# A change to a kernel

A Trainium2 kernel in raw Bass. Each change is traced through the code before it is run; then its result is given, and at the end why.

## The inputs

The reference program's inputs, by name, type and shape:

~~~text
L0_attn_x: float32 [4, 1024, 128]
L0_attn_Wq: float32 [2, 128, 128]
L0_attn_Wk: float32 [128, 128]
L0_attn_Wv: float32 [128, 128]
L0_attn_Wo: float32 [128, 256]
L0_ffn_wg1: float32 [128, 32]
L0_ffn_bg1: float32 [32]
L0_ffn_wg2: float32 [32, 40]
L0_ffn_bg2: float32 [40]
L0_ffn_We: float32 [20, 128, 128]
L0_ffn_be: float32 [20, 128]
L1_attn_W_in: float32 [384, 128]
L1_attn_W_out: float32 [128, 128]
L1_attn_ln_g: float32 [128]
L1_attn_ln_b: float32 [128]
L1_ffn_w1: float32 [4, 128, 512]
L1_ffn_b1: float32 [4, 512]
L1_ffn_w2: float32 [4, 512, 128]
L1_ffn_b2: float32 [4, 128]
L1_ffn_wr: float32 [128, 4]
L1_ffn_br: float32 [4]
L2_attn_q_w: float32 [128, 128]
L2_attn_q_b: float32 [128]
L2_attn_k_w: float32 [128, 128]
L2_attn_k_b: float32 [128]
L2_attn_v_w: float32 [128, 128]
L2_attn_v_b: float32 [128]
L2_attn_out_w: float32 [128, 128]
L2_attn_out_b: float32 [128]
L2_attn_rel_emb: float32 [32, 16]
L2_attn_grep_w: float32 [8, 8]
L2_attn_grep_b: float32 [8]
L2_attn_grep_a: float32 [16]
L2_ffn_w_q: float32 [2048, 128]
L2_ffn_keys: float32 [8, 32, 2, 128]
L2_ffn_expert_down: float32 [1024, 128]
L2_ffn_expert_up: float32 [1024, 128]
L2_ffn_norm_w: float32 [128]
L3_attn_A: float32 [64, 64]
L3_attn_Bm: float32 [128, 64]
L3_attn_W_imp: float32 [128, 64]
L3_attn_W_router: float32 [64, 128]
L3_attn_compress: float32 [64, 128, 128]
L3_attn_K: float32 [4096, 128]
L3_attn_V: float32 [4096, 128]
L3_ffn_gate_w: float32 [8, 128]
L3_ffn_expert_bias: float32 [8]
L3_ffn_w_up: float32 [8, 176, 128]
L3_ffn_w_down: float32 [8, 128, 176]
L3_ffn_shared_w_up: float32 [176, 128]
L3_ffn_shared_w_down: float32 [128, 176]
~~~

## The kernel

This version passes the check below. Parts that the changes do not touch are left out, as marked.

~~~python
from contextlib import ExitStack
import concourse.bass as bass
from concourse import mybir
import numpy as np
F32 = mybir.dt.float32
BF16 = mybir.dt.bfloat16
U32 = mybir.dt.uint32
ALU = mybir.AluOpType
ACT = mybir.ActivationFunctionType
AX = mybir.AxisListType
P = 128
B = 4
# ... lines 13 to 16 left out
PER_HALF = HALF // P
# ... lines 18 to 20 left out
        self.sem, self.per, self.unit, self.ahead = room.sem(name), per, unit, int(ahead)
# ... lines 22 to 62 left out
class Steps:
    def __init__(self, eng, sem):
        self.eng, self.sem, self.n = eng, sem, 0
    def do(self, instruction):
        self.n += 1
        return instruction.then_inc(self.sem, 1)
# ... lines 69 to 71 left out
    def link(self, instruction):
        self.do(instruction)
        self.settle()
# ... lines 75 to 90 left out
    def sb(self, name, shape, dtype=F32):
        return self.ctx.enter_context(self.nc.sbuf_tensor(f"{self.stage}_{name}", shape, dtype))
    def psum(self, name, shape, dtype=F32):
        return self.ctx.enter_context(self.nc.psum_tensor(f"{self.stage}_{name}", shape, dtype))
    def sem(self, name):
        sem = self.nc.alloc_semaphore(f"{self.stage}_{name}")
        self.sems.append(sem)
        return sem
# ... lines 99 to 106 left out
        self.c, self.at = c, {n: room.sb(n, list(c[n].shape)) for n in c}
# ... lines 108 to 141 left out
def rsqrt_on_pool(steps, pool, out, value, plus_eps, eps, power):
    steps.link(pool.tensor_tensor(plus_eps, value, eps, ALU.add))
    return pool.tensor_tensor(out, plus_eps, power, ALU.pow)
# ... lines 145 to 152 left out
def causal_attention_stage(nc, x_in, x_out, c, next_weights, next_x):
    HEADS = 2
    UNITS = TILES
    PAIRS = [(u + 2) // 2 for u in range(UNITS)]
    with ExitStack() as ctx:
# ... lines 158 to 164 left out
        power = m.sb("power", [P, 1]); eps = m.sb("eps", [P, 1])
# ... lines 166 to 178 left out
        plus_eps = m.sb("plus_eps", [P, 2]); rstd = m.sb("rstd", [P, 2])
# ... lines 180 to 183 left out
        consts = m.event("consts", 0, 16); tables_in = m.event("tables_in", 0, 16); built = m.sem("built"); passed = m.sem("passed")
# ... lines 185 to 197 left out
        moments_ready = m.event("moments_ready", UNITS)
        rstd_ready = m.event("rstd_ready", UNITS)
        y_ready = m.event("y_ready", 1)
# ... lines 201 to 206 left out
        def _(sp):
# ... lines 208 to 213 left out
            def next_batch(b, following):
# ... lines 215 to 218 left out
                sp.wait_ge(y_ready.sem, y_ready.value(b, 1))
# ... lines 220 to 231 left out
        def _(pool):
            steps = Steps(pool, pool_steps)
            pool.memset(power[:], -0.5).then_inc(built, 1)
            pool.memset(eps[:], LN_EPS).then_inc(built, 1)
            pool.wait_ge(consts.sem, 16 * len(loads))
            pool.tensor_copy(ident_b[:], ident[:]).then_inc(built, 1)
            pool.tensor_copy(mask_b[:], mask_f[:]).then_inc(built, 1)
            pool.wait_ge(built, 4)
            with pool.Fori(0, B) as b:
# ... lines 241 to 247 left out
                for u in range(UNITS):
                    s = u % 2
                    pool.wait_ge(moments_ready.sem, moments_ready.value(b, u + 1))
                    rsqrt_on_pool(steps, pool, rstd[:, s:s + 1], moments[:, s, 1:2],
                                                plus_eps[:, s:s + 1], eps[:], power[:]).then_inc(rstd_ready.sem, rstd_ready.unit)
                steps.restart()
        @block.scalar
        def _(act):
            with act.Fori(0, B) as b:
# ... lines 257 to 267 left out
                def exps(u):
                    s, keys = u % 2, (u + 1) * P
                    for h in range(HEADS):
                        act.wait_ge(maxed.sem, maxed.value(b, u * HEADS + h + 1))
                        act.activation(probs[:, s, h, 0:keys], scores[:, h, 0:keys], ACT.Exp,
                                                bias=neg_max[:, s, h:h + 1],
# ... lines 274 to 289 left out
        def _(dve):
            steps = Steps(dve, dve_steps)
            dve.wait_ge(tables_in.sem, 16 * len(tables))
            with dve.Fori(0, B) as b:
# ... lines 294 to 316 left out
                def residual(u):
# ... lines 318 to 328 left out
                    norm_stats(steps, dve, r[:, s:s + 1, :], stats[:, :, :], moments[:, s:s + 1, :]).then_inc(moments_ready.sem, moments_ready.unit)
# ... lines 330 to 352 left out
                normalise(UNITS - 1).then_inc(y_ready.sem, y_ready.unit)
                steps.restart()
        @block.tensor
        def _(pe):
            pe.wait_ge(consts.sem, 16 * len(loads))
            pe.wait_ge(built, 4)
# ... lines 359 to 432 left out
def gated_experts_and_linear_attention_stage(nc, x_in, x_out, fetched, first_x, c, next_weights, next_x):
# ... lines 434 to 446 left out
    with ExitStack() as ctx:
        m = Room(ctx, nc, "ml")
        wg1, bg1, wg2, we, be, ident = (fetched.at[n] for n in ("wg1", "bg1", "wg2", "we", "be", "ident"))
        power = m.sb("power", [P, 2 * TILES]); eps = m.sb("eps", [P, PER_HALF]); eps_l2 = m.sb("eps_l2", [P, 2 * TILES])
# ... lines 451 to 458 left out
        moments = m.sb("moments", [P, 2, 2]); plus_eps = m.sb("plus_eps", [P, 2])
        rstd = m.sb("rstd", [P, 2])
# ... lines 461 to 466 left out
        minus_mean = m.sb("minus_mean", [P, 2]); mid_offset = m.sb("mid_offset", [P, 2, 2]); minus_one = m.sb("minus_one", [P, 2])
# ... lines 468 to 480 left out
        built = m.sem("built"); consts = m.sem("consts")
# ... lines 482 to 487 left out
        moments_ready, rstd_ready, mid_ready = (m.sem(n) for n in ("moments_ready", "rstd_ready", "mid_ready"))
        mid_moments_ready, mid_offset_ready, xn_ready, doubled, kv_ready, inv_ready = (
            m.sem(n) for n in ("mid_moments_ready", "mid_offset_ready", "xn_ready", "doubled", "kv_ready", "inv_ready"))
        w_sum_ready, r2_ready, moments2_ready, rstd2_ready, y_ready = (
            m.sem(n) for n in ("w_sum_ready", "r2_ready", "moments2_ready", "rstd2_ready", "y_ready"))
# ... lines 493 to 495 left out
        def after(eng, sem, count):
            if count > 0:
                eng.wait_ge(sem, count)
# ... lines 499 to 559 left out
        def half_of(g):
            return slice(g * PER_HALF, (g + 1) * PER_HALF)
# ... lines 562 to 592 left out
        def _(sp):
            def load(b):
                if b > 1:
                    sp.wait_ge(V.free.sem, taken_from_V("bias", (b - 1) * PER_BATCH - 1))
                sp.dma_start(x[b % 2][:], x_in[b]).then_inc(x_loaded[b % 2], 16)
            def store(b, g):
                sp.wait_ge(y_ready, b * HALVES + g + 1)
                sp.dma_start(x_out[b][:, half_of(g), :], y[:, g]).then_inc(stored[g], 16)
# ... lines 601 to 613 left out
        def _(pool):
            steps = Steps(pool, pool_steps)
            pool.memset(power[:], -0.5).then_inc(built, 1)
            pool.memset(eps[:], LN_EPS).then_inc(built, 1)
            pool.memset(eps_l2[:], EPS_L2).then_inc(built, 1)
            pool.memset(minus_one[:], -1.0).then_inc(built, 1)
            pool.wait_ge(built, 5)
# ... lines 621 to 628 left out
            def root(w):
                pool.wait_ge(moments_ready, w + 1)
                rsqrt_on_pool(steps, pool, rstd[:], moments[:, :, 1], plus_eps[:], eps[:, 0:2], power[:, 0:2]).then_inc(rstd_ready, 1)
            def mid_root(w):
# ... lines 633 to 638 left out
                pool.tensor_tensor(mid_offset[:, w % 2], minus_mean[:], mid_rstd[:, w % 2], ALU.mult).then_inc(mid_offset_ready, 1)
            def lengths(b, part):
# ... lines 641 to 645 left out
                rsqrt_on_pool(steps, pool, inv[:, b % 2, :, tiles], norms[:, b % 2, :, tiles], plus_eps_l2[:].rearrange(wide, a=2)[:, :, tiles],
                              eps_l2[:].rearrange(wide, a=2)[:, :, tiles], power[:].rearrange(wide, a=2)[:, :, tiles]).then_inc(inv_ready, 1)
            def root2(b, g):
                pool.wait_ge(moments2_ready, b * HALVES + g + 1)
                rsqrt_on_pool(steps, pool, rstd2[:, g], moments2[:, g, :, 1], plus_eps2[:, g], eps[:], power[:, 0:PER_HALF]).then_inc(rstd2_ready, 1)
# ... lines 651 to 670 left out
        def _(act):
# ... lines 672 to 676 left out
            def take_hT(b, g):
                act.wait_ge(A.full.sem, A.to_take(0))
                bank = A.take()
                act.activation(hT[0:H, b % 2, g * HALF:(g + 1) * HALF], bank[0:H, :], ACT.Gelu, bias=bg1[:]).then_inc(A.free.sem, 1)
# ... lines 681 to 698 left out
            def normalise_mid(w):
                b = w // PER_BATCH
                act.wait_ge(mid_offset_ready, w + 1)
                for i, t in enumerate(tiles_of(w)[1]):
                    ins = act.activation(xn[:, w % 2, i, :], mid[:, b % 2, t, :], ACT.Identity,
                                         bias=mid_offset[:, w % 2, i:i + 1], scale=mid_rstd[:, w % 2, i:i + 1])
# ... lines 705 to 710 left out
            def take_xnT(w):
# ... lines 712 to 715 left out
                act.activation(xnT[:, w % 2, :], bank[:, 0:2 * P], ACT.Identity, bias=shift[:], scale=gain[:]).then_inc(A.free.sem, 1)
# ... lines 717 to 766 left out
        def _(dve):
            steps = Steps(dve, dve_steps)
            dve.memset(hT[H:H + 1, :, :], 1.0).then_inc(built, 1)
            def route(b):
# ... lines 771 to 778 left out
                steps.do(dve.tensor_tensor(chosen[:], logits[:], spread(best[:, :, 1], 2, E), ALU.is_ge))
            def gate(b):
                dve.wait_ge(exps_ready, b + 1)
                steps.link(dve.tensor_reduce(total[:], exps[:], AX.X, ALU.add))
                steps.do(dve.reciprocal(inv_total[:], total[:]))
# ... lines 784 to 795 left out
            def add_outs(w, n):
# ... lines 797 to 799 left out
                for e in range(n * PER_FILL, (n + 1) * PER_FILL):
                    at = e % PER_FILL * P
                    for i, t in enumerate(tiles):
# ... lines 803 to 807 left out
                        elif n == VECTOR_FILLS[0]:
                            dve.wait_ge(V.free.sem, taken_from_V("bias", w))
# ... lines 810 to 814 left out
            def close(w):
# ... lines 816 to 820 left out
                norm_stats(steps, dve, r[:, w % 2], stats[:], moments[:]).then_inc(moments_ready, 1)
            def normalise(w):
                b, tiles = tiles_of(w)
                dve.wait_ge(rstd_ready, w + 1)
                norm_apply(dve, mid[:, b % 2, pair_of(w), :], r[:, w % 2], moments[:], rstd[:]).then_inc(mid_ready, 1)
# ... lines 826 to 833 left out
            def close_out(b, g):
# ... lines 835 to 838 left out
                after(dve, y_ready, (b - 1) * HALVES + g + 1 if b else 0)
# ... lines 840 to 852 left out
            def normalise_out(b, g):
                dve.wait_ge(rstd2_ready, b * HALVES + g + 1)
                after(dve, stored[g], 16 * b)
                norm_apply(dve, y[:, g], r2[:, g], moments2[:, g], rstd2[:, g]).then_inc(y_ready, 1)
            route(0)
            gate(0)
            for w in range(SLOTS):
                b, k = divmod(w, PER_BATCH)
# ... lines 861 to 890 left out
        def _(pe):
# ... lines 892 to 910 left out
            def route(b):
                if b == 0:
                    pe.wait_ge(built, 5)
# ... lines 914 to 975 left out
            for w in range(SLOTS):
                b, k = divmod(w, PER_BATCH)
# ... lines 978 to 1002 left out
def experts_and_across_batches_stage(nc, x_in, x_out, fetched, first_x, c, next_weights, next_x, next_w_sim):
# ... lines 1004 to 1012 left out
    UNITS = TILES
    WORK = UNITS * CHUNKS
    with ExitStack() as ctx:
# ... lines 1016 to 1019 left out
        power = m.sb("power", [P, S]); eps = m.sb("eps", [P, S])
        gelu_b1 = m.sb("gelu_b1", [P, CHUNKS, E])
        idle = m.sb("idle", [E, P]); offset = m.sb("offset", [E, P]); idle_all = m.sb("idle_all", [P, P])
# ... lines 1023 to 1027 left out
        r = m.sb("r", [P, S, P]); stats = m.sb("stats", [P, S, 6]); moments = m.sb("moments", [P, S, 2])
        plus_eps = m.sb("plus_eps", [P, S]); rstd = m.sb("rstd", [P, S])
        y1 = m.sb("y1", [P, S, P])
        w = m.sb("w", [P, COLS]); qw = m.sb("qw", [P, P]); bias = m.sb("bias", [P, COLS]); qb = m.sb("qb", [P, P])
# ... lines 1032 to 1047 left out
        consts = m.sem("consts"); built = m.sem("built"); cleared = m.sem("cleared")
# ... lines 1049 to 1054 left out
        shifted_ready, exps_ready, gates_ready, began, moments_ready, rstd_ready, y1_ready = (
            m.sem(n) for n in ("shifted_ready", "exps_ready", "gates_ready", "began", "moments_ready", "rstd_ready", "y1_ready"))
        base_ready, gate_ready, biased_ready, exps2_ready, probs_ready, weighed, context_ready = (
            m.sem(n) for n in ("base_ready", "gate_ready", "biased_ready", "exps2_ready", "probs_ready", "weighed", "context_ready"))
        moments2_ready, rstd2_ready, y_ready, handed_on = (
            m.sem(n) for n in ("moments2_ready", "rstd2_ready", "y_ready", "handed_on"))
        dve_steps, pool_steps = m.sem("dve_steps"), m.sem("pool_steps")
        loads = [(w[:, 0:3 * P], c["w"]), (qw[:], c["qw"]), (bias[:, 0:3 * P], c["bias"]), (qb[:], c["qb"]),
# ... lines 1063 to 1066 left out
        def after(eng, sem, count):
            if count > 0:
                eng.wait_ge(sem, count)
# ... lines 1070 to 1108 left out
        def _(sp):
# ... lines 1110 to 1114 left out
            def store(t):
                sp.wait_ge(y_ready, t + 1)
# ... lines 1117 to 1129 left out
        def _(pool):
            steps = Steps(pool, pool_steps)
            pool.memset(power[:], -0.5).then_inc(built, 1)
            pool.memset(eps[:], LN_EPS).then_inc(built, 1)
            pool.wait_ge(built, 2)
            pool.wait_ge(consts, 16 * len(loads))
            def root1(t):
                pool.wait_ge(moments_ready, t + 1)
                rsqrt_on_pool(steps, pool, rstd[:], moments[:, :, 1], plus_eps[:], eps[:], power[:]).then_inc(rstd_ready, 1)
# ... lines 1139 to 1143 left out
            def root2(t):
                pool.wait_ge(moments2_ready, t + 1)
                rsqrt_on_pool(steps, pool, rstd2[:], moments2[:, :, 1], plus_eps2[:], eps[:], power[:]).then_inc(rstd2_ready, 1)
# ... lines 1147 to 1154 left out
            def hand_on(t):
                pool.wait_ge(y_ready, t + 1)
# ... lines 1157 to 1170 left out
        def _(act):
# ... lines 1172 to 1176 left out
            def take_hidden(t, n):
                act.wait_ge(A.full.sem, A.to_take(0))
                bank = A.take()
                act.activation(hT[:, (t * CHUNKS + n) % (LAG + 1), :], bank[:], ACT.Gelu, bias=b1[:, n:n + 1]).then_inc(A.free.sem, 1)
# ... lines 1181 to 1228 left out
        def _(dve):
            steps = Steps(dve, dve_steps)
            def route(t):
# ... lines 1232 to 1236 left out
                for s in range(S):
                    steps.do(dve.max(best[:, s, :], logits[:, s, :]))
                steps.settle()
                dve.tensor_tensor(shifted[:], logits[:, :, 0:E], spread(best[:, :, 0], 2, E), ALU.subtract).then_inc(shifted_ready, 1)
                steps.do(dve.tensor_tensor(chosen[:], logits[:, :, 0:E], spread(best[:, :, 1], 2, E), ALU.is_ge))
            def gates_of(t):
# ... lines 1243 to 1246 left out
                steps.link(dve.reciprocal(inv_chosen[:], sum_chosen[:]))
# ... lines 1248 to 1271 left out
            def close1(t):
                dve.wait_ge(O.free.sem, taken_from_O(t, E - 1))
                norm_stats(steps, dve, r[:], stats[:], moments[:]).then_inc(moments_ready, 1)
            def normalise1(t):
                dve.wait_ge(rstd_ready, t + 1)
                after(dve, base_ready, t)
                norm_apply(dve, y1[:], r[:], moments[:], rstd[:]).then_inc(y1_ready, 1)
            def add_qkv_bias(t):
                if t == 0:
                    dve.wait_ge(w_ready, 1)
                for s in range(S):
                    dve.wait_ge(V.full.sem, V.to_take(0))
                    bank = V.take()
                    dve.tensor_tensor(qkv[:, s, :], bank[:, 0:COLS], bias[:], ALU.add).then_inc(V.free.sem, 1)
            def score(t):
                dve.wait_ge(V.free.sem, taken_from_V("qkv", t, S - 1))
                after(dve, context_ready, t)
                for i in range(S):
                    steps.do(dve.tensor_tensor(product[:, i, :].rearrange("p (j n) -> p j n", j=S),
# ... lines 1291 to 1294 left out
            def bias_scores(t):
                dve.wait_ge(gate_ready, t + 1)
                steps.link(dve.tensor_scalar(gate[:], gate[:], 1.0, None, ALU.add))
                steps.do(dve.reciprocal(ga[:], gate[:, :, :, 0]))
                steps.link(dve.reciprocal(gb[:], gate[:, :, :, 1]))
# ... lines 1300 to 1309 left out
            def probabilities(t):
                dve.wait_ge(exps2_ready, t + 1)
                steps.link(dve.tensor_reduce(total[:], probs[:].rearrange("p i j h -> p i h j"), AX.X, ALU.add))
                steps.link(dve.reciprocal(inv[:], total[:]))
# ... lines 1314 to 1321 left out
            def close2(t):
# ... lines 1323 to 1325 left out
                after(dve, y_ready, t)
# ... lines 1327 to 1329 left out
            def normalise2(t):
# ... lines 1331 to 1333 left out
                norm_apply(dve, y[:, t % 2], r2[:], moments2[:], rstd2[:]).then_inc(y_ready, 1)
            def add_idle():
# ... lines 1336 to 1339 left out
                dve.tensor_tensor(offset[:], b2[:], idle[:], ALU.subtract).then_inc(idle_ready, 1)
# ... lines 1341 to 1345 left out
            def prepare_blocks():
# ... lines 1347 to 1349 left out
                steps.do(dve.tensor_scalar(w[:, 0:P], w[:, 0:P], SCALE, None, ALU.mult))
                steps.do(dve.tensor_scalar(bias[:, 0:P], bias[:, 0:P], SCALE, None, ALU.mult))
                steps.do(dve.tensor_reduce(grep_b2[:], grep_b[:].rearrange("p (a e) -> p a e", a=2), AX.X, ALU.add))
            def prepare_gates():
# ... lines 1354 to 1358 left out
                dve.tensor_scalar(bias[:, G0:COLS], bank[:, 0:2 * HEADS], SCALE, None, ALU.mult).then_inc(V.free.sem, 1)
                dve.wait_ge(V.free.sem, taken_from_V("gates_b"))
                steps.settle()
                gate_bias = bias[:, G0:COLS].rearrange("p (h a) -> p h a", a=2)
                dve.tensor_tensor(gate_bias, gate_bias, spread(grep_b2[:], 1, HEADS), ALU.add).then_inc(w_ready, 1)
            steps.do(dve.memset(ones[:], 1.0))
            steps.do(dve.memset(logits[:], -3e38))
            steps.do(dve.memset(gelu_b1[:], 0.0))
# ... lines 1367 to 1412 left out
        def _(pe):
# ... lines 1414 to 1435 left out
            def output(t, n):
                e, k = divmod(n, PER_EXPERT)
# ... lines 1438 to 1454 left out
            def offsets(t):
# ... lines 1456 to 1458 left out
                for s in range(S):
                    ins = pe.matmul(bank[:, s * P:(s + 1) * P], gT[:, t % 2, s * P:(s + 1) * P], offset[:], start=True, stop=True)
# ... lines 1461 to 1495 left out
            def similarities():
# ... lines 1497 to 1500 left out
                for n in range(2 * KEY_HEADS):
                    for upper in range(2):
                        first = place_of_keys(*divmod(n, 2), upper)
# ... lines 1504 to 1508 left out
            for t in range(UNITS + 2):
                for n in range(CHUNKS):
# ... lines 1511 to 1540 left out
                    if LAG <= done < WORK + LAG:
                        output(*divmod(done - LAG, CHUNKS))
def product_keys_stage(nc, x_in, x_out, fetched, first_x, w_sim, next_weights, next_x):
# ... lines 1544 to 1554 left out
    ALL = B * TILES
    GROUPS = B * HALVES
    PER_FILL = HEADS
    BUILT = [(t, h) for t in range(ALL) for h in range(HEADS)]
# ... lines 1559 to 1562 left out
    with ExitStack() as ctx:
        m = Room(ctx, nc, "pk")
        down, up, gain, ident, corners = (fetched.at[n] for n in ("down", "up", "gain", "ident", "corners"))
        power = m.sb("power", [P, TILES]); eps = m.sb("eps", [P, TILES])
# ... lines 1567 to 1571 left out
        plus_eps = m.sb("plus_eps", [P, PER_HALF]); plus_eps_rms = m.sb("plus_eps_rms", [P, TILES])
# ... lines 1573 to 1582 left out
        moments = m.sb("moments", [P, PER_HALF, 2]); rstd = m.sb("rstd", [P, PER_HALF])
# ... lines 1584 to 1588 left out
        built = m.sem("built"); laid = m.sem("laid")
# ... lines 1590 to 1596 left out
        moments_ready, rstd_ready, y_ready = (m.sem(n) for n in ("moments_ready", "rstd_ready", "y_ready"))
        dve_steps, pool_steps = m.sem("dve_steps"), m.sem("pool_steps")
        def after(eng, sem, count):
            if count > 0:
                eng.wait_ge(sem, count)
        def gelus_beside(t):
            if t == 0:
                return []
            g, k = divmod(t + PER_HALF - 1, PER_HALF)
            return [(g, k * PER_TILE + i) for i in range(PER_TILE)] if g < GROUPS else []
        def fills_of_A():
# ... lines 1608 to 1611 left out
            for t in range(ALL):
                beside = [("gelu", g, ch) for g, ch in gelus_beside(t)]
                if t + 2 < ALL:
# ... lines 1615 to 1619 left out
                if t + 2 < ALL:
# ... lines 1621 to 1629 left out
        def half_of(g):
            return slice(g % HALVES * PER_HALF, (g % HALVES + 1) * PER_HALF)
# ... lines 1632 to 1636 left out
        def _(sp):
# ... lines 1638 to 1640 left out
            def store(g):
                sp.wait_ge(y_ready, g + 1)
                sp.dma_start(x_out[g // HALVES][:, half_of(g), :], y[:, g % 2]).then_inc(stored[g % 2], 16)
            load(1)
            next_weights.load(sp)
            for g in range(GROUPS):
                if g % HALVES == 1 and g // HALVES + 2 < B:
                    load(g // HALVES + 2)
                if g == GROUPS - 1:
# ... lines 1650 to 1653 left out
            for g in range(2):
                sp.wait_ge(stored[g], 16 * GROUPS // 2)
        @block.gpsimd
        def _(pool):
            steps = Steps(pool, pool_steps)
            pool.memset(power[:], -0.5).then_inc(built, 1)
            pool.memset(eps[:], LN_EPS).then_inc(built, 1)
            pool.memset(eps_rms[:], EPS).then_inc(built, 1)
            pool.wait_ge(built, 3)
            def norm(b):
                pool.wait_ge(squared, b + 1)
                rsqrt_on_pool(steps, pool, inv[:], mean_sq[:], plus_eps_rms[:], eps_rms[:], power[:]).then_inc(inv_ready, 1)
            def rsqrt(g):
                pool.wait_ge(moments_ready, g + 1)
                rsqrt_on_pool(steps, pool, rstd[:], moments[:, :, 1], plus_eps[:], eps[:, 0:PER_HALF],
                              power[:, 0:PER_HALF]).then_inc(rstd_ready, 1)
# ... lines 1670 to 1676 left out
            rsqrt(GROUPS - 1)
        @block.scalar
        def _(act):
# ... lines 1680 to 1740 left out
            for t in range(ALL):
                b, at = divmod(t, TILES)
                chained = t + 2 < ALL
# ... lines 1744 to 1762 left out
        def _(dve):
# ... lines 1764 to 1770 left out
            def tops_of(t, heads):
                dve.wait_ge(A.free.sem, taken_from_A("sims", t, 0))
                for h in heads:
                    for s in range(2):
                        steps.do(dve.max(tops[:, h, s, :], keys_of(sims[:, t % KEPT], h, s)))
# ... lines 1776 to 1783 left out
            def pairs_of(t):
                steps.settle()
                steps.do(dve.tensor_reduce(largest[:], tops[:].rearrange("p h s k -> p h (s k)"), AX.X, ALU.max,
                                           apply_absolute_value=True))
                steps.do(dve.tensor_tensor(pairs[:], spread(tops[:, :, 0, :], 3, TOP),
                                           spread(tops[:, :, 1, :], 2, TOP), ALU.add))
            def best_of(t):
                steps.settle()
                for h in range(HEADS):
                    steps.do(dve.max(best[:, h, :], pairs[:, h].rearrange("p a b -> p (a b)")))
# ... lines 1794 to 1805 left out
            def weigh(t):
                g, at = divmod(t, PER_HALF)
# ... lines 1808 to 1811 left out
            def finish(g):
                dve.wait_ge(up_full, g + 1)
                after(dve, rstd_ready, g)
                dve.tensor_tensor(r[:], to_dve[:].rearrange("p (t d) -> p t d", d=P),
                                  x[g // HALVES % 2][:, half_of(g), :], ALU.add).then_inc(up_free, 1)
                dve.wait_ge(up_free, g + 1)
                norm_stats(steps, dve, r[:], stats[:], moments[:]).then_inc(moments_ready, 1)
            def normalise(g):
                dve.wait_ge(rstd_ready, g + 1)
                after(dve, stored[g % 2], 16 * (g // 2))
                norm_apply(dve, y[:, g % 2], r[:], moments[:], rstd[:]).then_inc(y_ready, 1)
# ... lines 1823 to 1830 left out
            for t in range(ALL):
                b, at = divmod(t, TILES)
                more = t + 1 < ALL
                for h in range(HEADS):
# ... lines 1835 to 1837 left out
                    if t + 2 < ALL:
# ... lines 1839 to 1862 left out
            weigh(ALL - 1)
            finish(GROUPS - 1)
            normalise(GROUPS - 1)
            steps.restart()
        @block.tensor
        def _(pe):
# ... lines 1869 to 1877 left out
            def score(t):
                b, at = divmod(t, TILES)
# ... lines 1880 to 1882 left out
            def transpose_parts(t, s):
                pe.wait_ge(low_ready, t + 1)
                bank = claim_A()
                for n in range(PER_FILL):
                    h, c = divmod(s * PER_FILL + n, FILLS)
# ... lines 1888 to 1892 left out
            def project_down(numbers):
                for g, ch in numbers:
                    b, half = divmod(g, HALVES)
# ... lines 1896 to 1922 left out
            def project_up(t):
                g, i = divmod(t, PER_HALF)
# ... lines 1925 to 1942 left out
            for t in range(ALL):
                b, at = divmod(t, TILES)
                chained = t + 2 < ALL
# ... lines 1946 to 1964 left out
            pe.wait_ge(weighed_ready, ALL)
            project_up(ALL - 1)
def top_keys_stage(nc, x_in, x_out, fetched, first_x, c, next_weights, next_x):
# ... lines 1968 to 1975 left out
    ALL = B * TILES
    GROUPS = B * HALVES
    KEPT = 4
    SLOTS = 8
# ... lines 1980 to 1985 stand in the diff
        m = Room(ctx, nc, "tk")
        bmT, a_first, aT_first, w_imp, router, ident = (fetched.at[n] for n in ("bmT", "a", "aT", "w_imp", "router", "ident"))
        powers = [m.sb(f"powers{i}", [STATE, n, STATE]) for i, n in enumerate(RADIX)]; power_T = m.sb("power_T", [STATE, STATE])
        inputs = m.sb("inputs", [P, FIRST, STATE])
# ... lines 1990 to 1997 stand in the diff
        state = m.sb("state", [STATE, B]); state_wide = m.sb("state_wide", [STATE, HALVES, P])
        importance = m.sb("importance", [P, B, TILES]); imp = m.sb("imp", [P, B, TILES])
        pref_max = m.sb("pref_max", [P, B, TILES]); pref_sum = m.sb("pref_sum", [P, B, TILES])
        imp_max = m.sb("imp_max", [P, B]); imp_wide = m.sb("imp_wide", [P, B, P]); imp_sum = m.sb("imp_sum", [P, B])
# ... lines 2002 to 2011 left out
        total = m.sb("total", [P, 2 * TILES]); inv = m.sb("inv", [P, KEPT_R])
        r = m.sb("r", [P, KEPT_R, P]); stats = m.sb("stats", [P, KEPT_R, 6])
        moments = m.sb("moments", [P, KEPT_R, 2]); rstd = m.sb("rstd", [P, KEPT_R]); offset = m.sb("offset", [P, KEPT_R])
# ... lines 2015 to 2019 left out
        big = m.event("big", 0, 16); built = m.sem("built")
# ... lines 2021 to 2029 left out
        router_ready, importance_full = m.sem("router_ready"), m.sem("importance_full")
        chain_full, chain_ready, exp_ready = m.sem("chain_full"), m.sem("chain_ready"), m.sem("exp_ready")
        squeeze_full, squeeze_ready = m.sem("squeeze_full"), m.sem("squeeze_ready")
        S = m.ring("S", score_banks, 0)
# ... lines 2034 to 2040 stand in the diff
        def made_by(step):
            l, m = STEPS[step]
            new = [(l, i) for i in range(m + 1, 2 * m + 1)]
            if 2 * m < RADIX[l]:
# ... lines 2045 to 2050 left out
        def after(eng, sem, count):
            if count > 0:
                eng.wait_ge(sem, count)
# ... lines 2054 to 2058 left out
        def half_of(g):
            return slice(g % HALVES * PER_HALF, (g % HALVES + 1) * PER_HALF)
        block = m.begin()
        @block.sync
        def _(sp):
# ... lines 2064 to 2068 left out
            def load(g):
                sp.wait_ge(r_ready, (g + 1 - HALVES) * PER_HALF)
                sp.dma_start(x[:, half_of(g)], x_in[g // HALVES][:, half_of(g), :]).then_inc(x_again[g % HALVES], 16)
            def store(g):
                sp.wait_ge(y_ready, (g + 1) * PER_HALF)
                sp.dma_start(x_out[g // HALVES][:, half_of(g), :], y[:, half_of(g), :]).then_inc(stored[g % HALVES], 16)
            for g in range(HALVES, GROUPS + HALVES):
                if g < GROUPS:
                    load(g)
                if g == GROUPS + 1:
                    for i in range(HALVES):
                        sp.wait_ge(stored[i], 16 * (B - 1))
                    sp.dma_start(next_x.x[:], x_out[0]).then_inc(next_x.arrived, 16)
                store(g - HALVES)
            for i in range(HALVES):
                sp.wait_ge(stored[i], 16 * B)
        @block.gpsimd
# ... lines 2086 to 2102 stand in the diff
                after(pool, mixed, t + 1 - SLOTS)
                for k in range(TOP):
# ... lines 2105 to 2116 stand in the diff
                for g in range(HALVES):
                    act.wait_ge(X.full.sem, X.to_take(0))
                    bank = X.take()
                    act.activation(xT[:, b, g * HALF:(g + 1) * HALF], bank[:], ACT.Copy).then_inc(X.free.sem, 1)
# ... lines 2121 to 2143 left out
            def weigh(t):
# ... lines 2145 to 2148 left out
                act.activation(weight[:, slot, :], best[:, slot, :], ACT.Exp, bias=minus[:, slot, :],
                               accum_out=total[:, t % (2 * TILES):t % (2 * TILES) + 1]).then_inc(weight_ready, 1)
            def scale(t):
                slot = t % SLOTS
                act.wait_ge(weight_ready, t + 1)
                act.wait_ge(gathered[slot], 16 * TOP * (t // SLOTS + 1))
                for k in range(TOP):
# ... lines 2156 to 2161 stand in the diff
                if at == 0:
                    act.wait_ge(offset_ready, g + 1)
                    after(act, stored[g % HALVES], 16 * (g // HALVES))
                act.activation(y[:, t % TILES, :], r[:, own, :], ACT.Identity, bias=offset[:, own:own + 1],
                               scale=rstd[:, own:own + 1]).then_inc(y_ready, 1)
            for t in range(ALL):
                for ch in range(CHUNKS):
                    if ch == CHUNKS // 2 and t >= MIX_LAG:
                        scale(t - MIX_LAG)
                    if ch == CHUNKS - 1 and t >= NORM_LAG:
                        normalise(t - NORM_LAG)
                    act.wait_ge(S.full.sem, S.to_take(0))
                    bank = S.take()
# ... lines 2175 to 2180 stand in the diff
                    keep_q(t)
            weigh(ALL - 1)
# ... lines 2183 to 2188 stand in the diff
            steps = Steps(dve, dve_steps)
            steps.do(dve.memset(neuron_pair[:], 0.0))
            for l in range(len(RADIX)):
                steps.do(dve.tensor_copy(powers[l][:, 0, :], ident[0:STATE, 0:STATE]))
            for h in range(2):
                steps.do(dve.tensor_copy(both[:, h, :], ident[0:NEURONS, 0:NEURONS]))
# ... lines 2195 to 2214 left out
            def keep_chunks(group):
                dve.wait_ge(fold_full, group + 1)
                dve.tensor_copy(chunk[:, 2 * group:2 * group + 2, :],
                                to_dve[2 + group][0:STATE, 0:2 * CHUNKS_OF].rearrange("s (b c) -> s b c", b=2)).then_inc(fold_ready, 1)
# ... lines 2219 to 2254 left out
            steps.link(dve.reciprocal(pref_sum[:], pref_sum[:]))
# ... lines 2256 to 2266 left out
            steps.do(dve.reciprocal(imp_sum[:], to_dve[1][:, 0:B]))
# ... lines 2268 to 2271 left out
            steps.do(dve.tensor_tensor(neuron_two[:], to_dve[3][:, 0:B], imp_sum[:], ALU.mult))
            steps.link(dve.tensor_tensor(neuron_sum[:], to_dve[3][:, B:2 * B], imp_sum[:], ALU.mult))
            steps.link(dve.tensor_scalar(neuron_sum[:], neuron_sum[:], 1e-8, None, ALU.add))
            steps.link(dve.reciprocal(neuron_sum[:], neuron_sum[:]))
# ... lines 2276 to 2296 left out
            def close(t):
                g, at = divmod(t, PER_HALF)
                own = t % KEPT_R
# ... lines 2300 to 2302 left out
                dve.wait_ge(weight_ready, t + 1)
                after(dve, y_ready, t + 1 - KEPT_R)
                steps.link(dve.reciprocal(inv[:, own:own + 1], total[:, t % (2 * TILES):t % (2 * TILES) + 1]))
                dve.scalar_tensor_tensor(r[:, own, :], mix_banks[t % len(mix_banks)][:, 0:P], inv[:, own:own + 1],
                                         x[:, t % TILES, :], ALU.mult, ALU.add).then_inc(r_ready, 1)
# ... lines 2308 to 2320 stand in the diff
            pe.wait_ge(fetched.arrived.sem, fetched.all_in)
            def turn(b):
                if b == 0:
                    pe.wait_ge(first_x.arrived, 16)
                else:
# ... lines 2326 to 2354 left out
            def sum_chunks(group):
                pe.wait_ge(inputs_ready, 2)
                pe.wait_ge(X.free.sem, X.free.value(0, (group + 1) * 2 * HALVES))
                moving = xT[:, 2 * group:2 * group + 2, :].rearrange("p b (c j) -> p b c j", j=FIRST)
                out = to_dve[2 + group][0:STATE, 0:2 * CHUNKS_OF].rearrange("s (b c) -> s b c", b=2)
# ... lines 2360 to 2411 left out
                    ins = pe.matmul(importance_bank[:, b * TILES + t:b * TILES + t + 1], xT[:, b, t * P:(t + 1) * P], h_proj[:, b:b + 1],
                                    start=True, stop=True)
            ins.then_inc(importance_full, 1)
            pe.wait_ge(chain_ready, 1)
# ... lines 2416 to 2422 stand in the diff
                for t in range(TILES):
                    ins = pe.matmul(to_dve[2][0:NEURONS, b:b + 1], pref[:, b, t, :], share[:, b, t:t + 1], start=t == 0, stop=t == TILES - 1)
            ins.then_inc(chain_full, 1)
            pe.wait_ge(chain_ready, 5)
# ... lines 2427 to 2453 left out
            def mix(t):
                slot = t % SLOTS
                pe.wait_ge(scaled, t + 1)
                after(pe, r_ready, t + 1 - len(mix_banks))
# ... lines 2458 to 2461 left out
            for t in range(ALL):
                b, at = divmod(t, TILES)
# ... lines 2464 to 2478 left out
            for t in range(ALL - MIX_LAG, ALL):
                mix(t)
        X.close(); L.close(); CA.close(); CD.close()
def routed_experts_stage(nc, x_in, x_out, fetched, first_x):
# ... lines 2483 to 2486 left out
    UNITS = HALVES * PAIRS
    ALL = B * UNITS
# ... lines 2489 to 2492 left out
    with ExitStack() as ctx:
        m = Room(ctx, nc, "moe3")
        gate, bias, up32, up_tail32, down32, down_tail32, shared_up, shared_down, shared_down_tail, lay32, ident = (
            fetched.at[n] for n in ("gate", "bias", "up", "up_tail", "down", "down_tail", "shared_up", "shared_down", "shared_down_tail", "lay", "ident"))
# ... lines 2497 to 2500 left out
        power = m.sb("power", [P, PER_HALF]); eps = m.sb("eps", [P, PER_HALF]); plus_eps = m.sb("plus_eps", [P, PER_HALF])
# ... lines 2502 to 2510 left out
        moments = m.sb("moments", [P, PER_HALF, 2]); rstd = m.sb("rstd", [P, PER_HALF])
# ... lines 2512 to 2518 left out
        built, cast = m.sem("built"), m.sem("cast")
# ... lines 2520 to 2526 left out
        moments_ready, rstd_ready, y_ready = (m.sem(n) for n in ("moments_ready", "rstd_ready", "y_ready"))
# ... lines 2528 to 2530 left out
        def after(eng, sem, count):
            if count > 0:
                eng.wait_ge(sem, count)
        def fills_of_A():
            fills = [("xT", 0, g) for g in range(HALVES)] + [("shared", 0, n) for n in range(SHARED)]
            for unit in range(ALL):
                b, u = divmod(unit, UNITS)
# ... lines 2538 to 2548 left out
        def half_of(g):
            return slice(g * PER_HALF, (g + 1) * PER_HALF)
# ... lines 2551 to 2554 left out
        def _(sp):
# ... lines 2556 to 2558 left out
            def store(b, g):
                sp.wait_ge(y_ready, b * HALVES + g + 1)
                sp.dma_start(x_out[b][:, half_of(g), :], y[:, g]).then_inc(stored[g], 16)
# ... lines 2562 to 2571 left out
        def _(pool):
            steps = Steps(pool, pool_steps)
            pool.memset(power[:], -0.5).then_inc(built, 1)
            pool.memset(eps[:], LN_EPS).then_inc(built, 1)
            pool.wait_ge(built, 2)
# ... lines 2577 to 2580 left out
            def root(b, g):
                pool.wait_ge(moments_ready, b * HALVES + g + 1)
                rsqrt_on_pool(steps, pool, rstd[:], moments[:, :, 1], plus_eps[:], eps[:], power[:]).then_inc(rstd_ready, 1)
            for n in range(SHARED):
                square_shared(0, n)
            for b in range(B):
                if b > 0:
                    root(b - 1, 1)
# ... lines 2589 to 2591 left out
                root(b, 0)
            root(B - 1, 1)
        @block.scalar
        def _(act):
# ... lines 2596 to 2633 left out
            for unit in range(ALL):
                b, u = divmod(unit, UNITS)
# ... lines 2636 to 2653 left out
        def _(dve):
# ... lines 2655 to 2658 left out
            def score_of(b):
                dve.wait_ge(expo_ready, b + 1)
                steps.link(dve.tensor_scalar(expo[:], expo[:], 1.0, None, ALU.add))
                steps.link(dve.reciprocal(score[:], expo[:]))
                steps.link(dve.tensor_tensor(biased[:], score[:], spread(bias[:], 1, TILES), ALU.add))
                for t in range(TILES):
                    steps.do(dve.max(best[:, t, :], biased[:, t, :]))
# ... lines 2666 to 2671 left out
            def scale(unit):
                b, u = divmod(unit, UNITS)
# ... lines 2674 to 2688 left out
            def finish(b, g):
                half = b * HALVES + g
                dve.wait_ge(turned_full, half + 1)
                after(dve, y_ready, half)
                dve.tensor_tensor(r[:], turned[:].rearrange("p (t d) -> p t d", d=P), x[b % 3][:, half_of(g), :],
                                  ALU.add).then_inc(turned_free, 1)
                dve.wait_ge(turned_free, half + 1)
                norm_stats(steps, dve, r[:], stats[:], moments[:]).then_inc(moments_ready, 1)
            def normalise(b, g):
                dve.wait_ge(rstd_ready, b * HALVES + g + 1)
                after(dve, stored[g], 16 * b)
                norm_apply(dve, y[:, g], r[:], moments[:], rstd[:]).then_inc(y_ready, 1)
# ... lines 2701 to 2703 left out
            for unit in range(ALL):
                b, u = divmod(unit, UNITS)
                more = b + 1 < B
                if unit + 1 < ALL:
# ... lines 2708 to 2726 left out
        def _(pe):
# ... lines 2728 to 2744 left out
            def shared_hidden(b, n):
                g, tail = divmod(n, 2)
# ... lines 2747 to 2761 left out
            def widen(unit):
                b, u = divmod(unit, UNITS)
                g, pair = divmod(u, PAIRS)
# ... lines 2765 to 2784 left out
            def project_down(unit):
                g, pair = divmod(unit % UNITS, PAIRS)
# ... lines 2787 to 2810 left out
            for unit in range(ALL):
                b, u = divmod(unit, UNITS)
                more = b + 1 < B
                if unit + 1 < ALL:
# ... lines 2815 to 2836 left out
            for unit in range(ALL - DOWN_LAG, ALL):
# ... lines 2838 to 2894 left out
def arrays_across_batches(i):
# ... lines 2896 to 2900 left out
    return {
        "w": np.concatenate([i["L2_attn_q_w"].T, i["L2_attn_k_w"].T, i["L2_attn_v_w"].T], axis=1),
        "qw": i["L2_attn_q_w"],
        "bias": row(np.concatenate([i["L2_attn_q_b"], i["L2_attn_k_b"], i["L2_attn_v_b"]])),
# ... lines 2905 to 2934 left out
def arrays_routed_experts(i):
# ... lines 2936 to 2944 left out
    return {
        "gate": i["L3_ffn_gate_w"].T, "bias": on_every_partition(i["L3_ffn_expert_bias"]),
# ... lines 2947 to 3003 left out
~~~

## The check

Each version is built for the chip and then run in the instruction-level simulator with its race detector on. The run must end, and the outputs must be finite and agree with the reference within bounds. A version can fail by a data race, a semaphore race, a deadlock, NaN or inf, wrong values, a read of memory that it has not written, or a refusal by the build. The simulator fills memory that was never written with NaN and refuses most reads of bytes that still belong to an earlier tile. The race detector takes semaphore waits and drains, with what follows from them, as order. Queue order serves between TensorE's matmuls and transposes, except in the row-tile case below; on another engine it does not order a compute instruction's write after an earlier compute instruction's read, whatever the distance. It also counts as data races, when nothing orders them, two engines on one PSUM bank and 32-partition quadrant, reads included; two matmuls from different row tiles of one tiling mode into one bank and quadrant; and two Pool instructions in which different Q7 cores both read or both write the same 16 partitions, the cores being counted from each operand's start partition. A wait on an engine's compute instruction covers its earlier compute instructions. Most reads of SBUF or PSUM bytes last written under another tensor's name are refused, padding included.

## Change 1, to the kernel above

~~~diff
--- before.py
+++ after.py
@@ -1980,6 +1980,7 @@
     MIX_LAG = 6
     CLOSE_LAG = 5
     NORM_LAG = 3 * PER_HALF + 2
+    ROOT_LAG = 2 * PER_HALF + 2
     KEPT_R = 2 * PER_HALF
     SQRT_WIDTH = float(P) ** 0.5
     with ExitStack() as ctx:
@@ -1990,8 +1991,7 @@
         h_proj = m.sb("h_proj", [P, B])
         keys = m.sb("keys", [P, KEYS])
         ones = m.sb("ones", [P, P])
-        power = m.sb("power", [P, PER_HALF]); eps = m.sb("eps", [P, PER_HALF]); plus_eps = m.sb("plus_eps", [P, PER_HALF])
-        minus_one = m.sb("minus_one", [P, PER_HALF]); minus_mean = m.sb("minus_mean", [P, PER_HALF])
+        eps = m.sb("eps", [P, 1]); deviation = m.sb("deviation", [P, KEPT_R])
         x = first_x.x; xT = m.sb("xT", [P, B, T])
         values = m.sb("values", [P, SLOTS, TOP, P])
         chunk = m.sb("chunk", [STATE, B, CHUNKS_OF]); block_sum = m.sb("block_sum", [STATE, B, LATER])
@@ -2034,7 +2034,8 @@
         best_ready, minus_ready, index_ready, weight_ready, scaled, mixed = (
             m.sem(n) for n in ("best_ready", "minus_ready", "index_ready", "weight_ready", "scaled", "mixed"))
         gathered = [m.sem(f"gathered{i}") for i in range(SLOTS)]
-        r_ready, moments_ready, offset_ready, y_ready = (m.sem(n) for n in ("r_ready", "moments_ready", "offset_ready", "y_ready"))
+        r_ready, moments_ready, deviation_ready, offset_ready, y_ready = (
+            m.sem(n) for n in ("r_ready", "moments_ready", "deviation_ready", "offset_ready", "y_ready"))
         dve_steps, pool_steps = m.sem("dve_steps"), m.sem("pool_steps")
         big_loads = [(compress, c["compress"]), (keys[:], c["keys"])]
         STEPS = [(l, m) for l, radix in enumerate(RADIX) for m in (1, 2, 4, 8) if m < radix]
@@ -2086,17 +2087,8 @@
         def _(pool):
             steps = Steps(pool, pool_steps)
             pool.memset(ones[:], 1.0).then_inc(built, 1)
-            pool.memset(power[:], -0.5).then_inc(built, 1)
             pool.memset(eps[:], LN_EPS).then_inc(built, 1)
-            pool.memset(minus_one[:], -1.0).then_inc(built, 1)
-            pool.wait_ge(built, 4)
-            def root(g):
-                group = half_of(g)
-                pool.wait_ge(moments_ready, (g + 1) * PER_HALF)
-                after(pool, offset_ready, g)
-                steps.do(pool.tensor_tensor(minus_mean[:], moments[:, group, 0], minus_one[:], ALU.mult))
-                steps.link(rsqrt_on_pool(steps, pool, rstd[:, group], moments[:, group, 1], plus_eps[:], eps[:], power[:]))
-                pool.tensor_tensor(offset[:, group], minus_mean[:], rstd[:, group], ALU.mult).then_inc(offset_ready, 1)
+            pool.wait_ge(built, 2)
             def gather(t):
                 slot = t % SLOTS
                 pool.wait_ge(index_ready, t + 1)
@@ -2105,12 +2097,8 @@
                     pool.indirect_dma_start(
                         out=values[:, slot, k, :], out_offset=None, in_=c["values"],
                         in_offset=bass.IndirectOffsetOnAxis(ap=index[slot][:, k:k + 1], axis=0)).then_inc(gathered[slot], 16)
-            for t in range(ALL + CLOSE_LAG):
-                if t < ALL:
-                    gather(t)
-                g, at = divmod(t - CLOSE_LAG, PER_HALF)
-                if g >= 0 and at == PER_HALF - 1:
-                    root(g)
+            for t in range(ALL):
+                gather(t)
         @block.scalar
         def _(act):
             def take_x(b):
@@ -2156,6 +2144,10 @@
                     last = act.activation(values[:, slot, k, :], values[:, slot, k, :], ACT.Copy,
                                           scale=weight[:, slot, k:k + 1])
                 last.then_inc(scaled, 1)
+            def deviate(g):
+                group = half_of(g)
+                act.wait_ge(moments_ready, (g + 1) * PER_HALF)
+                act.activation(deviation[:, group], moments[:, group, 1], ACT.Sqrt, bias=eps[:]).then_inc(deviation_ready, 1)
             def normalise(t):
                 g, at = divmod(t, PER_HALF)
                 own = t % KEPT_R
@@ -2175,6 +2167,8 @@
                     if ch == 0:
                         after(act, index_ready, t + 1 - KEPT)
                     act.activation(scores[:, t % KEPT, ch * WIDE:(ch + 1) * WIDE], bank[:], ACT.Copy).then_inc(S.free.sem, 1)
+                if t >= ROOT_LAG and (t - ROOT_LAG) % PER_HALF == 0:
+                    deviate((t - ROOT_LAG) // PER_HALF)
                 if t >= 1:
                     weigh(t - 1)
                 if 1 <= t < B:
@@ -2183,6 +2177,8 @@
             for t in range(ALL, ALL + NORM_LAG):
                 if t < ALL + MIX_LAG:
                     scale(t - MIX_LAG)
+                if t >= ROOT_LAG and (t - ROOT_LAG) % PER_HALF == 0 and (t - ROOT_LAG) // PER_HALF < GROUPS:
+                    deviate((t - ROOT_LAG) // PER_HALF)
                 normalise(t - NORM_LAG)
         @block.vector
         def _(dve):
@@ -2308,13 +2304,24 @@
                 dve.wait_ge(r_ready, t + 1)
                 steps.link(dve.bn_stats(stats[:, own, :], r[:, own, :]))
                 dve.bn_aggr(moments[:, own, :], stats[:, own, :]).then_inc(moments_ready, 1)
+            def offset_of(g):
+                group = half_of(g)
+                dve.wait_ge(deviation_ready, g + 1)
+                after(dve, y_ready, (g - 1) * PER_HALF)
+                steps.link(dve.reciprocal(rstd[:, group], deviation[:, group]))
+                dve.scalar_tensor_tensor(offset[:, group], moments[:, group, 0], -1.0, rstd[:, group],
+                                         ALU.mult, ALU.mult).then_inc(offset_ready, 1)
             for t in range(ALL + CLOSE_LAG):
                 if t < ALL:
                     select(t)
                 if t >= CLOSE_LAG:
                     close(t - CLOSE_LAG)
+                    g, at = divmod(t - CLOSE_LAG, PER_HALF)
+                    if at == 1 and g >= 1:
+                        offset_of(g - 1)
                 if t % TILES == TILES - 1:
                     steps.restart()
+            offset_of(GROUPS - 1)
             steps.restart()
         @block.tensor
         def _(pe):
@@ -2416,7 +2423,7 @@
             for b in range(B):
                 ins = pe.transpose(to_dve[0][:, b * P:(b + 1) * P], imp_wide[:, b, :], ident[:])
             ins.then_inc(chain_full, 1)
-            pe.wait_ge(built, 4)
+            pe.wait_ge(built, 2)
             pe.wait_ge(chain_ready, 4)
             pe.matmul(to_dve[1][:, 0:B], ones[:], imp_sum[:], start=True, stop=True).then_inc(chain_full, 1)
             for b in range(B):
~~~

### Trace

1. Hunks in order.
 - ROOT_LAG = 2 * PER_HALF + 2 is added.
 - SBUF: power, plus_eps, minus_one and minus_mean go; eps shrinks to [P, 1]; deviation [P, KEPT_R] is new.
 - Semaphore deviation_ready is new.
 - Pool: two memsets go, the wait on `built` drops from 4 to 2, and root(g) and its calls go.
 - Scalar: deviate(g), a Sqrt of moments[:, group, 1] with bias eps, is added in the main loop and in the tail.
 - Vector: offset_of(g), a reciprocal and a scalar_tensor_tensor, is added in the loop and once after it.
 - TensorE: its wait on `built` drops from 4 to 2.

2. Sizes. The definitions of HALF and TILES are left out. A bank holds 512 fp32 and `xT[:, b, g * HALF:(g + 1) * HALF]` takes `bank[:]`, which suggests HALF = 512, PER_HALF = 4, TILES = 8, ALL = 32, GROUPS = 8. Then KEPT_R = 8, ROOT_LAG = 10, NORM_LAG = 14, MIX_LAG = 6, CLOSE_LAG = 5.

3. `built`. The old Pool code made four increments and waited for 4. Now ones and eps make two, and both printed waits ask for 2. A waiter in a left-out line cannot be checked. At 2, both memsets are complete, so the TensorE read of ones is covered.

4. Counts. In the main loop deviate fires at t = 10, 14, ..., 30 for g = 0..5. In the tail (t = 32..45) it fires at 34 and 38 for g = 6 and 7; t = 42 would give g = 8, which `< GROUPS` stops. On Vector, `at == 1 and g >= 1` holds for t - 5 = 5, 9, ..., 29, giving offset_of(0..6), and the call after the loop gives 7. deviation_ready and offset_ready both end at 8.

5. Can Scalar and Vector wait on each other in the middle? deviate(g) in Scalar trip 4g+10 waits for moments_ready 4g+4, which close(4g+3) supplies in Vector trip 4g+8. That close needs weight_ready 4g+4, y_ready 4g-4 and the mix of tile 4g+3. scale(4g+3) is in Scalar trip 4g+9 and normalise(4g-5) is in the same trip, so both are already issued. mix(4g+3) belongs to TensorE trip 4g+9. Scalar reaches deviate(g) only after taking all score banks of trip 4g+10, so TensorE is past that mix, going by the lag that its tail loop shows; the exact line is left out. On the way, Vector trip 4g+6 contains offset_of(g-1), which needs deviate(g-1) from Scalar trip 4g+6, also earlier.

6. Does offset_of stall Vector? offset_of(g) is in trip 4g+10, after close(4g+5), which already needs scale(4g+5) in Scalar trip 4g+11. It needs deviate(g) from Scalar trip 4g+10 and y_ready (g-1)*4, meaning normalise(4g-5) in Scalar trip 4g+9. It adds nothing later than close already demands. Scalar's normalise(4g) in trip 4g+14 waits for offset_ready g+1. In between, weigh(t-1) in Scalar trip t needs at most select(t-1), preceded by Vector trip t-2. For t-2 = 4g+10 the required deviate is two Scalar trips back, so no circle forms.

7. First and last trips. g = 0: trip 10 waits for moments_ready 4; offset_of(0) and offset_of(1) skip the y_ready wait (-4 and 0), with no older reader. End: close(31) is in Vector trip 36 and needs scale(31) and y_ready 24 (normalise(23)), both in Scalar trip 37. deviate(7) in trip 38 waits for moments_ready 32, which is then reachable. normalise(24), also in trip 38, needs offset_ready 7 from offset_of(6) in Vector trip 34, served by deviate(6) in Scalar trip 34. offset_of(7) follows the loop, and normalise(28) comes in trip 42.

8. Is eps written before Scalar reads it? Scalar has no printed wait on `built`. Pool runs `pool.wait_ge(built, 2)` and only then issues gathers, each incrementing gathered[slot]. scale(0), in Scalar trip 6, waits for `gathered[slot]` at 16 * TOP. deviate(0) is in trip 10. The chain memset, built, gather, gathered, Scalar orders the access.

9. deviation reuse. deviate(g) overwrites the half that the reciprocal in offset_of(g-2) read in Vector trip 4g+2. It first waits for moments_ready 4g+4, incremented by a bn_aggr of trip 4g+8. A wait on that later Vector instruction covers the reciprocal. The write of deviation before the read is ordered by `dve.wait_ge(deviation_ready, g + 1)`.

10. moments reuse. close(4g) in Vector trip 4g+5 overwrites a slot of group g-2. The Scalar reader, deviate(g-2), finished before offset_of(g-2) passed its deviation_ready wait in trip 4g+2. Vector's own scalar_tensor_tensor also read moments there, and queue order alone would not order the overwrite. `steps.link(dve.bn_stats(...))` waits for an instruction issued later than that reader, which covers it before bn_aggr writes. For the read itself, deviate(g) waited for moments_ready (g+1)*4, so all four bn_aggr results reach Vector through deviation_ready.

11. rstd and offset. Readers on Scalar are the normalise calls of group g-2, tiles 4g-8 to 4g-5. Within offset_of, the reciprocal is linked, so rstd is complete before scalar_tensor_tensor reads it; the Trainium skill's VectorE page warns that the DRAIN does not make such a read safe, and the link supplies the needed semaphore. offset_ready sits on the last Vector instruction, so Scalar's wait covers rstd too.

12. What did removing root take away? Its waits were moments_ready and offset_ready, plus pool_steps settles. Could gather have relied on them? Reuse of values is held by `after(pool, mixed, t + 1 - SLOTS)`, and the index by index_ready. Protection of index against Vector's rewrite is in left-out lines; the printed chain through gathered, scale and scaled does not pass through root. Pool's local steps object may go unused, which is harmless.

13. Operand legality and values. Sqrt reads a [P, 4] stepped fp32 SBUF operand and takes a [P, 1] bias, the form already used with `bias=bg1[:]`. The Trainium skill's ScalarE page gives func(scale * in + bias) and lists Sqrt as usable, with Rsqrt to be built from Sqrt and a reciprocal; the opposite order here gives the same 1/sqrt(var + eps). Exp and Sqrt lie in different table sets, and the build puts a load in front. Both tensor inputs start at partition 0. An immediate scalar is fine. SBUF use shrinks, and one semaphore is added.

14. restart. dve_steps gains one link per group, all before an existing restart; the last offset_of precedes the final `steps.restart()`. Its body is left out, but the reciprocal is already settled when scalar_tensor_tensor is issued.

15. Weighing. No certain or possible fault appears in the printed lines. The riskiest new access is Scalar's read of eps without a direct wait, closed by `act.wait_ge(gathered[slot], ...)` after Pool's wait on `built`. Next is Vector's rewrite of moments, closed by the bn_stats link. Residual risk sits in left-out lines: another wait on `built`, and the exact place of mix. The forecast is a pass.

Verdict before the run: it passes the check (chance of passing: 88 in 100).

### Result

The version passed the check. It also gave the right result on a Trainium2 chip.

## Why change 1 passed

A near version deadlocked:

~~~text
DeadlockException: Deadlock detected!
simulate(): machine quiescent with 19 timeline(s) still parked — deadlock:
  core 0 I-18697: parked on SemWait { wait: SyncWait { sync_type: semaphore, id: 151, ant_name: Some("tk_r_ready"), wait_mode: sem_ge_imm, wait_value: Some(4), wait_reg: None }, receive_overhead_ns: 0 }
  core 0 I-18736: parked on SemWait { wait: SyncWait { sync_type: semaphore, id: 139, ant_name: Some("tk_index_ready"), wait_mode: sem_ge_imm, wait_value: Some(1), wait_reg: None }, receive_overhead_ns: 8 }
[cut]
~~~

From that version to this one:

~~~diff
--- before.py
+++ after.py
@@ -2424,5 +2424,5 @@
                 ins = pe.transpose(to_dve[0][:, b * P:(b + 1) * P], imp_wide[:, b, :], ident[:])
             ins.then_inc(chain_full, 1)
-            pe.wait_ge(built, 4)
+            pe.wait_ge(built, 2)
             pe.wait_ge(chain_ready, 4)
             pe.matmul(to_dve[1][:, 0:B], ones[:], imp_sum[:], start=True, stop=True).then_inc(chain_full, 1)
~~~

The most easily missed break is the count on `built`. Pool now increments it twice, for `ones` and `eps`, and TensorE reads `ones` after `pe.wait_ge(built, 2)`, which both memsets together satisfy.

The near version kept `pe.wait_ge(built, 4)` there, its only difference, and deadlocked. The printed part of the message does not show that wait. It shows `tk_r_ready` at 4, likely sync's first `load`, and `tk_index_ready` at 1, likely Pool in `gather(0)`, past its own wait for 2. Both fit a TensorE that never issues the `ones` matmul and so starves Vector. The rule comes from the code: a `wait_ge` needs its semaphore to reach that value, which with increments of 1, as on `built`, takes that many increments.

The moved root work also holds. `deviate(g)` waits for `moments_ready`. `offset_of(g)` waits for `deviation_ready` and, before overwriting `rstd` and `offset`, for `y_ready` at `(g - 1) * PER_HALF`. `steps.link` completes the reciprocal before its result is read. Scalar's read of `eps` has no direct wait, but Pool passes `pool.wait_ge(built, 2)` before any gather, and `scale(0)` waits for `gathered[slot]` before `deviate(0)`.

The trace in hindsight. The forecast was right. Step 3 decided it: two increments, and both printed waits at 2; steps 4 to 11 closed the moved work. Step 2 inferred PER_HALF = 4 from left-out definitions. The near message's `tk_r_ready` value 4 equals `(g + 1 - HALVES) * PER_HALF` at g = HALVES, so it likely confirms that figure. Step 5 placed mix(4g+3) by guess, since its call in the main loop is left out, and steps 3, 12 and 14 had doubts over other waits on `built`, the reuse of `index` and the body of `restart`. The pass settles these for the check, and the separate chip run gave the right result.

To carry over. When a change removes increments from a setup semaphore, recount what remains and compare it with every wait on that semaphore on every engine, then trace each operand of the moved work to a wait that orders it.
